# A change to a kernel

A Trainium2 kernel in raw Bass. Each change is traced through the code before it is run; then its result is given, and at the end why.

## The inputs

From the reference program:

~~~python
kernel_name = 'mk_flamingo_gated_d1_seqx_r4_84b567'
~~~

The reference program's inputs, by name, type and shape:

~~~text
x: float32 [32, 256, 256]
ctx_1024: float32 [32, 77, 256]
mask_BxS2_ik0: int32 [32, 77]
g_xattn: float32 [1]
g_ffn: float32 [1]
L0_xattn_Wq: float32 [256, 256]
L0_xattn_bq: float32 [256]
L0_xattn_Wk: float32 [256, 256]
L0_xattn_bk: float32 [256]
L0_xattn_Wv: float32 [256, 256]
L0_xattn_bv: float32 [256]
L0_xattn_Wfc: float32 [256, 256]
L0_xattn_bfc: float32 [256]
L0_ffn_gate_kernel: float32 [256, 8]
L0_ffn_w0_kernel: float32 [8, 256, 512]
L0_ffn_w1_kernel: float32 [8, 256, 512]
L0_ffn_wo_kernel: float32 [8, 512, 256]
~~~

## The kernel

This version passes the check below. Parts that the changes do not touch are left out, as marked.

~~~python
from contextlib import ExitStack
import concourse.bass as bass
from concourse import mybir
F32 = mybir.dt.float32
BF16 = mybir.dt.bfloat16
F32R = mybir.dt.float32r
I32 = mybir.dt.int32
U32 = mybir.dt.uint32
ALU = mybir.AluOpType
ACT = mybir.ActivationFunctionType
AX_X = mybir.AxisListType.X
P = 128
EPS = 1e-5
MASKED = -1e10
TOP_K = 2
ROW = 2
def flamingo_gated_layer(nc, x, ctx_in, mask, g_xattn, g_ffn, Wq, bq, Wk, bk, Wv, bv, Wfc, bfc,
                         gate_kernel, w0, w1, wo, out):
    B, S, D = x.shape
    K2 = ctx_in.shape[1]
    HD = 16
    H = D // HD
    QT = S // P
    NT = B * QT
    DC = D // P
    E, _, F = w0.shape
    FC = F // P
    scale = float(HD) ** -0.5
    assert QT == 2 and DC == 2 and B % 4 == 0
# ... lines 30 to 37 stand in the diff
    CH = -(-HK // P)
# ... lines 39 to 44 stand in the diff
    RW = D + ROW
    routed = nc.dram_tensor("routed_rows", [(E * REGION + SPARE) * P, RW], F32, kind="Internal").ap()
    x_t = x.rearrange("b (t p) d -> b p t d", p=P)
# ... lines 48 to 50 left out
    QW = 2 * F + FC // DC * D
    FR = QW // F
    assert FR == 3 and FC // DC * D == F and NQ == B // 2
    EARLY = 2 * DC
    split_w = nc.dram_tensor("split_weights", [NQ, P, 2 * QW], F32, kind="Internal").ap()
    with ExitStack() as ctx, ExitStack() as attention:
        memory = ctx
        def sb(name, shape, dt=F32):
            return memory.enter_context(nc.sbuf_tensor(name, shape, dt))
        def ps(name, shape, dt=F32):
            return ctx.enter_context(nc.psum_tensor(name, shape, dt))
        def sem(name):
            return ctx.enter_context(nc.semaphore(name))
        ident = sb("ident", [P, P])
# ... lines 65 to 69 left out
        eid = sb("eid", [P, 4], I32)
        ewt = sb("ewt", [P, 4])
# ... lines 72 to 78 stand in the diff
        gate_sb = sb("gate_sb", [P, DC, E])
        bias = sb("bias", [P, 3, DC])
        bfc_rows = sb("bfc_rows", [P, D])
        gates = sb("gates", [P, 2])
        tanhg = sb("tanhg", [P, 2])
# ... lines 84 to 94 stand in the diff
        head_lt = sb("head_lt", [P, CH, H])
        head_of = sb("head_of", [P, CH, 3])
        token_id = sb("token_id", [P, NT])
        token_i = sb("token_i", [P, NT], I32)
        expert_i = sb("expert_i", [P, 2, E], I32)
        expert_f = sb("expert_f", [P, 2, E])
        half_neg = sb("half_neg", [P, 2])
        neg_one = sb("neg_one", [P, 1])
        region0 = sb("region0", [P, E])
        pad_rows = sb("pad_rows", [P, RW])
        pad_i = sb("pad_i", [P, 1], I32)
        xb = sb("xb", [P, 2, QT, D])
        xg = sb("xg", [P, 2, QT, D])
        cb = sb("cb", [K2, 2, D])
        xn = sb("xn", [P, QT, D])
        xnT = sb("xnT", [P, DC, S])
# ... lines 111 to 122 stand in the diff
        mx = sb("mx", [P, 2, H])
        neg_mx = sb("neg_mx", [P, 2, H - S_FULL * HB])
        rden = sb("rden", [P, H])
        on = sb("on", [P, D])
# ... lines 127 to 153 left out
        base = sb("base", [P, E])
# ... lines 155 to 162 left out
        one_e = sb("one_e", [P, E])
        tend = sb("tend", [P, E])
        skip = sb("skip", [P, E])
        tile_i = sb("tile_i", [P, MOE_T], I32)
        tile_f = sb("tile_f", [P, MOE_T])
        past = sb("past", [P, MOE_T, E])
# ... lines 169 to 175 stand in the diff
        w_all = sb("w_all", [P, NQ, 2, FR, F], F32R)
        banks4 = ps("banks4", [P, 4, 512])
        psS, psK, psY = banks4[:, 0:3], banks4[:, 3], banks4[:, 3, D:2 * D]
        psT = ps("psT", [P, 512])
        psG = ps("psG", [P, 512])
        psA = ps("psA", [P, 512])
        psB = ps("psB", [P, 512])
        raw_in, const_in, mask_in, gates_in = sem("raw_in"), sem("const_in"), sem("mask_in"), sem("gates_in")
        raw_w, w_lo, w_hi, split_out, w_in = sem("raw_w"), sem("w_lo"), sem("w_hi"), sem("split_out"), sem("w_in")
        gate_in, x_in, ctx_in_s = sem("gate_in"), [sem("x_in0"), sem("x_in1")], [sem("ctx_in0"), sem("ctx_in1")]
        x1_out, pad_out, scattered = [sem("x1_out0"), sem("x1_out1")], sem("pad_out"), [sem(f"scattered{j}") for j in range(4)]
# ... lines 187 to 199 stand in the diff
        oT_ps, oT_sb, y_ps, x1_done = sem("oT_ps"), sem("oT_sb"), sem("y_ps"), sem("x1_done")
        stat2, mvar2, eps2, rstd2, xn2_done = sem("stat2"), sem("mvar2"), sem("eps2"), sem("rstd2"), sem("xn2_done")
        n2T_ps, n2T_sb, g_ps, r_ps = sem("n2T_ps"), sem("n2T_sb"), sem("g_ps"), sem("r_ps")
        l_cp, l_max, l_idx, l_idf, l_oh, l_any, gap_done = (
            sem(n) for n in ("l_cp", "l_max", "l_idx", "l_idf", "l_oh", "l_any", "gap_done"))
        egap_done, w_sum, w_rec, w_one, w_done = (sem(n) for n in ("egap_done", "w_sum", "w_rec", "w_one", "w_done"))
# ... lines 206 to 210 left out
        et_in, etT_ps, etT_hi, etT_lo, h0_ps, h1_ps = [sem("et_in0"), sem("et_in1")], sem("etT_ps"), sem("etT_hi"), sem("etT_lo"), sem("h0_ps"), sem("h1_ps")
        hs_done, hg_done, hgT_ps, hgT_hi, hgT_lo, ey_ps, ey_done, eid_done, added = (
            sem(n) for n in ("hs_done", "hg_done", "hgT_ps", "hgT_hi", "hgT_lo", "ey_ps", "ey_done", "eid_done", "added"))
        CONST_LOADS = 1 + 3 * 2
        N_IOTA = 8
# ... lines 216 to 229 stand in the diff
            for u in range(unroll):
                body(u, u, 0)
            with eng.Fori(1, turns) as it:
                for u in range(unroll):
                    body(it * unroll + u, u, it)
            for u in range(n - turns * unroll):
                body(turns * unroll + u, u, turns)
        def known(v, least):
            return not isinstance(v, int) or v >= least
        def below(v, end):
            return not isinstance(v, int) or v < end
        def after(eng, *waits):
            for done, v in waits:
                eng.wait_ge(done, v)
            if waits:
                eng.sem_inc(passed[eng.engine], 1)
        def pad_experts(eng, experts):
            eng.wait_ge(tab, 1)
            for e in experts:
                r = eng.value_load(base_i[0:1, e:e + 1], min_val=e * REGION * P, max_val=e * REGION * P + NT * P)
                eng.dma_start(routed[bass.ds(r, P), :], pad_rows[:]).then_inc(pad_out, 16)
# ... lines 251 to 271 stand in the diff
                    sp.dma_start(w_raw[:, n], rows_[bass.ds(q * P, P), :]).then_inc(raw_w, 16)
                rows_ = wo.rearrange("e k d -> (e k) d")
                src = rows_[bass.ds(q * 2 * P, 2 * P), :].rearrange("(o p) d -> p o d", o=2)
                sp.dma_start(w_raw[:, 2].rearrange("p (o d) -> p o d", o=2), src).then_inc(raw_w, 16)
            def store_piece(q):
                sp.wait_ge(w_lo, FR * (q + 1))
                dst = split_w[q] if isinstance(q, int) else split_w[bass.ds(q, 1)].rearrange("o p n -> p (o n)")
                sp.dma_start(dst, w_part[:].rearrange("p s r f -> p (s r f)").bitcast(F32)).then_inc(split_out, 16)
            def fetch_part(q, part):
                if q or part:
# ... lines 282 to 305 stand in the diff
                if early:
                    fetch_part(u * DC + 1, 0)
                    fetch_part(u * DC + 1, 1)
            batches(sp, batch)
# ... lines 310 to 324 left out
        def _(gp):
            gp.memset(ident[:], 0.0).then_inc(iota_done, 1)
            gp.wait_ge(iota_done, 1)
            gp.affine_select(out=ident[:], in_=ident[:], compare_op=ALU.not_equal, fill=1.0, base=0,
                             pattern=[[-1, P]], channel_multiplier=1).then_inc(ident_done, 1)
            gp.iota(head_i[:], [[P, CH], [-K2, H]], base=0, channel_multiplier=1).then_inc(iota_done, 1)
            gp.iota(own_i[:], [[-HD, HC]], base=0, channel_multiplier=1).then_inc(iota_done, 1)
            gp.iota(token_i[:], [[P, NT]], base=0, channel_multiplier=1).then_inc(iota_done, 1)
            gp.iota(expert_i[:], [[0, 2], [1, E]], base=0, channel_multiplier=0).then_inc(iota_done, 1)
            gp.iota(tile_i[:], [[1, MOE_T]], base=0, channel_multiplier=0).then_inc(iota_done, 1)
            gp.iota(pad_i[:], [[0, 1]], base=NT * P, channel_multiplier=1).then_inc(iota_done, 1)
            gp.memset(upper[:], 1.0).then_inc(iota_done, 1)
# ... lines 337 to 342 stand in the diff
                gp.tensor_scalar(neg1[:], mv1[:, :, 0], 0.0, -1.0, ALU.add, ALU.mult).then_inc(eps1, 1)
                if known(b, 1):
                    gp.wait_ge(xn_done, QT * b)
                gp.wait_ge(eps1, 2 * (b + 1))
# ... lines 347 to 370 stand in the diff
                gp.tensor_scalar(ve2[:], mv2[:, 1:2], EPS, 1.0, ALU.add, ALU.mult).then_inc(eps2, 1)
                gp.tensor_scalar(neg2[:], mv2[:, 0:1], 0.0, -1.0, ALU.add, ALU.mult).then_inc(eps2, 1)
# ... lines 373 to 390 left out
            def scatter(i, u4):
                after(gp, (slot_done, i + 1), (w_done, i + 1), (row_copy, i + 1), (row_id, i + 1))
                for k in range(TOP_K):
                    gp.indirect_dma_start(out=routed, out_offset=bass.IndirectOffsetOnAxis(ap=slot[:, u4, k:k + 1], axis=0),
                                          in_=rows[:, u4, k, :], in_offset=None).then_inc(scattered[u4], 16)
            def split_low(q, r):
# ... lines 397 to 416 stand in the diff
                        weigh(i - 3, (u4 - 3) % 4)
# ... lines 418 to 459 left out
        def _(act):
# ... lines 461 to 474 left out
            def ctx_evac(b):
                act.wait_ge(ctxT_ps, b + 1)
                if known(b, 1):
                    act.wait_ge(v_nat, b)
                act.copy(ctxT[:].rearrange("p c k -> p (c k)"), psK[:, 0:DC * K2]).then_inc(ctxT_sb, 1)
            def norm_1(b, u):
                act.wait_ge(rstd1, b + 1)
                if known(b, 1):
                    act.wait_ge(xT_ps, b)
                for t in range(QT):
                    act.activation(xn[:, t], xb[:, u, t], ACT.Identity, bias=shift1[:, t:t + 1], scale=rs1[:, t:t + 1]).then_inc(xn_done, 1)
# ... lines 486 to 495 stand in the diff
                if known(i, 1) and g == 0:
                    act.wait_ge(o_ps, i)
                act.copy(probT[:, c0:c1].rearrange("p c q -> p (c q)"), psT[:, 0:(c1 - c0) * P]).then_inc(t_sb, 1)
            def exp_scores(i, t):
                act.wait_ge(s_neg, i + 1)
                for j, h in enumerate(range(S_FULL * HB, H)):
                    act.activation(prob[:, t, h * K2:(h + 1) * K2], psS[:, S_FULL, j * K2:(j + 1) * K2], ACT.Exp,
                                   bias=neg_mx[:, t, j:j + 1], scale=scale).then_inc(s_heads, 1)
# ... lines 504 to 536 left out
            def v_first(b):
                act.wait_ge(v_nat, b + 1)
                act.copy(vparts[:, 0], psA[0:K2, 0:D]).then_inc(v_part, 1)
            norm_1(0, 0)
# ... lines 541 to 554 stand in the diff
                    t_evac(i, 1)
                    if known(i, 1):
# ... lines 557 to 567 stand in the diff
                        n2_evac(i - 2)
                    if t == 0 or more:
                        exp_scores(i + 1, 1 - t)
                    if known(i, 2):
                        copy_row(i - 2, (u4 - 2) % 4)
# ... lines 573 to 586 stand in the diff
            norm_2(NT - 2, 0, 2, LOOPS - 1)
# ... lines 588 to 627 left out
        @block.vector
# ... lines 629 to 639 stand in the diff
                    dve.wait_ge(rstd1, b)
                for t in range(QT):
                    dve.bn_stats(st1[:, t], xb[:, u, t]).then_inc(stat1, 1)
                after(dve, (stat1, QT * (b + 1)))
                for t in range(QT):
                    dve.bn_aggr(mv1[:, t], st1[:, t]).then_inc(mvar1, 1)
# ... lines 646 to 693 stand in the diff
            def k_split(b, part):
                dve.wait_ge(k_raw, DC * (b + 1))
                if part == 0:
                    dve.tensor_copy(kT2[:, 0], kT[:]).then_inc(k_hi, 1)
                else:
                    dve.wait_ge(k_hi, b + 1)
                    dve.tensor_tensor(kT2[:, 1], kT[:], kT2[:, 0].bitcast(F32), ALU.subtract).then_inc(k_sb, 1)
            def v_split(b, part):
                if part == 0:
                    dve.wait_ge(v_part, 3 * b + 1)
                    dve.tensor_tensor(vrest[:], psA[0:K2, 0:D], vparts[:, 0], ALU.subtract).then_inc(v_rest, 1)
                elif part == 1:
                    dve.wait_ge(v_rest, b + 1)
                    dve.tensor_copy(vparts[:, 1], vrest[:]).then_inc(v_part, 1)
                else:
                    dve.wait_ge(v_part, 3 * b + 2)
                    dve.tensor_tensor(vparts[:, 2], vrest[:], vparts[:, 1], ALU.subtract).then_inc(v_part, 1)
            def v_evac(b, u):
                dve.wait_ge(v_ps, b + 1)
                dve.tensor_tensor(vbd[:, u, :, :, 0:HD].rearrange("p c h d -> p (c h) d"),
                                  psA[:, 0:CH * 3 * HD].rearrange("p (n d) -> p n d", d=HD),
                                  head_of[:].rearrange("p c (h o) -> p (c h) o", o=1).to_broadcast([P, CH * 3, HD]), ALU.mult).then_inc(v_sb, 1)
            split = S_FULL * HB
            S_PARTS = [(psS[:, 0:S_FULL, 0:HB * K2].rearrange("p n (h k) -> p n h k", k=K2), 0, S_FULL, HB),
                       (psS[:, S_FULL:S_FULL + 1, 0:(H - split) * K2].rearrange("p n (h k) -> p n h k", k=K2), split, 1, H - split)]
            def s_largest(i, t, part):
                dve.wait_ge(s_ps, i + 1)
                sv, h0, n, k = S_PARTS[part]
# ... lines 722 to 770 left out
            def place(i, u4):
                dve.tensor_tensor(picked[:], chosen[:], pos[:].rearrange("p (o e) -> p o e", o=1).to_broadcast([P, TOP_K, E]), ALU.mult).then_inc(pick_done, 1)
                dve.wait_ge(pick_done, i + 1)
                dve.tensor_reduce(slotf[:], picked[:], AX_X, ALU.add).then_inc(slotf_done, 1)
                dve.wait_ge(slotf_done, i + 1)
                dve.tensor_copy(slot[:, u4], slotf[:]).then_inc(slot_done, 1)
                dve.wait_ge(base_done, i + 1)
# ... lines 778 to 833 stand in the diff
                        place(i - 3, (u4 - 3) % 4)
# ... lines 835 to 898 left out
        def _(pe):
            pe.wait_ge(ident_done, 2)
            pe.wait_ge(raw_in, 16 * 4)
            for n in range(4):
                for c in range(DC):
# ... lines 904 to 910 stand in the diff
                    pe.wait_ge(k_raw, DC * b)
                for c in range(DC):
                    m = pe.transpose(psK[:, c * K2:(c + 1) * K2], cb[:, u, c * P:(c + 1) * P], ident[0:K2, 0:K2])
                m.then_inc(ctxT_ps, 1)
            def keys(b):
                pe.wait_ge(ctxT_sb, b + 1)
                for a in range(2):
                    for c in range(DC):
                        m = pe.matmul(psK[:, a * K2:(a + 1) * K2], wT["wk"][:, c, a * P:(a + 1) * P], ctxT[:, c], start=(c == 0), stop=(c == DC - 1))
                m.then_inc(k_ps, 1)
            def x_T(b):
                pe.wait_ge(xn_done, QT * (b + 1))
                if known(b, 1):
                    pe.wait_ge(v_sb, b)
                for c in range(DC):
                    for t in range(QT):
                        m = pe.transpose(psA[:, c * S + t * P:c * S + (t + 1) * P], xn[:, t, c * P:(c + 1) * P], ident[:])
                m.then_inc(xT_ps, 1)
            def queries(b, a):
                pe.wait_ge(xT_sb, b + 1)
                for c in range(DC):
                    m = pe.matmul(psA[:, a * S:(a + 1) * S], wT["wq"][:, c, a * P:(a + 1) * P], xnT[:, c], start=(c == 0), stop=(c == DC - 1))
                if a == DC - 1:
                    m.then_inc(q_ps, 1)
            def values(b):
                pe.wait_ge(q_lo, DC * (b + 1))
                for c in range(DC):
                    m = pe.matmul(psA[0:K2, 0:D], ctxT[:, c], wT["wv"][:, c], start=(c == 0), stop=(c == DC - 1))
                m.then_inc(v_nat, 1)
            def flatten_values(b):
                pe.wait_ge(v_part, 3 * (b + 1))
                for j in range(CH):
                    s = P * j % K2
                    h = first_head[j]
# ... lines 945 to 965 stand in the diff
                if g == 0:
# ... lines 967 to 1008 left out
            def rank(i):
                pe.wait_ge(l_any, i + 1)
                pe.matmul(psG[:, D + E:D + 2 * E], upper[:], chosen_any[:], start=True, stop=True)
                pe.matmul(psG[:, D + 2 * E:D + 3 * E], ones[:], chosen_any[:], start=True, stop=True).then_inc(r_ps, 1)
            pe.wait_ge(wT_sb, 4)
            ctx_T(0, 0, 0)
            x_T(0)
            keys(0)
# ... lines 1017 to 1077 stand in the diff
            project(NT - 1)
            n2_T(NT - 2, 2)
# ... lines 1080 to 1093 left out
            def weight(e, c, part, run, first=0, n=F):
                at = ((c * 2 + part) * FR + run) * F + first
# ... lines 1096 to 1157 left out
def kernel(**inputs):
# ... lines 1159 to 1168 left out
    B, S, D = inputs["x"].shape
# ... lines 1170 to 1173 left out
~~~

## The check

Each version is built for the chip and then run in the instruction-level simulator with its race detector on. The run must end, and the outputs must be finite and agree with the reference within bounds. A version can fail by a data race, a semaphore race, a deadlock, NaN or inf, wrong values, a read of memory that it has not written, or a refusal by the build. The simulator fills memory that was never written with NaN and refuses most reads of bytes that still belong to an earlier tile. The race detector takes semaphore waits and drains, with what follows from them, as order. Queue order serves between TensorE's matmuls and transposes, except in the row-tile case below; on another engine it does not order a compute instruction's write after an earlier compute instruction's read, whatever the distance. It also counts as data races, when nothing orders them, two engines on one PSUM bank and 32-partition quadrant, reads included; two matmuls from different row tiles of one tiling mode into one bank and quadrant; and two Pool instructions in which different Q7 cores both read or both write the same 16 partitions, the cores being counted from each operand's start partition. A wait on an engine's compute instruction covers its earlier compute instructions. Most reads of SBUF or PSUM bytes last written under another tensor's name are refused, padding included.

## Change 1, to the kernel above

~~~diff
--- before.py
+++ after.py
@@ -30,8 +30,6 @@
     HB = 512 // K2
     HC = P // HD
     S_BANKS = [(n, h, min(HB, H - h)) for n, h in enumerate(range(0, H, HB))]
-    S_PIECES = [(n, c, max(h, c * HC), min(h + k, (c + 1) * HC)) for n, h, k in S_BANKS for c in range(DC)
-                if max(h, c * HC) < min(h + k, (c + 1) * HC)]
     S_FULL = H // HB
     assert len(S_BANKS) == 3 and S_FULL == 2
     HK = H * K2
@@ -39,6 +37,13 @@
     first_head = [min(P * c // K2, H - 3) for c in range(CH)]
     VW = HD + 1
     T_GROUPS = [(0, 4), (4, 8), (8, CH)]
+    PR = 2 * HD
+    NP = H // 2
+    PC = P // PR
+    MASK_ROW = 3 * PR
+    STACK = MASK_ROW + 1
+    STACKED = ((0, 0), (0, 1), (1, 0))
+    assert HB % 2 == 0 and PC * DC == NP and STACK <= P
     REGION = NT + 1
     MOE_T = NT * TOP_K + E - 1
     SPARE = MOE_T - NT * TOP_K
@@ -72,7 +77,9 @@
         etT = sb("etT", [P, 2, 2, DC, P], F32R)
         hgT = sb("hgT", [P, 2, FC, P], F32R)
         memory = attention
-        sb("early_weights", [P, EARLY * 2 * QW])
+        early_w = sb("early_weights", [P, EARLY * 2 * QW])
+        raw = early_w[:, 0:4 * DC * D].rearrange("p (n c d) -> p n c d", n=4, c=DC)
+        masked = early_w[0:1, 4 * DC * D:4 * DC * D + B * K2]
         w_raw = sb("w_raw", [P, FR, F])
         w_part = sb("w_part", [P, 2, FR, F], F32R)
         wT = {n: sb(f"{n}T", [P, DC, D]) for n in ("wk", "wq", "wv", "wfc")}
@@ -84,11 +91,11 @@
         upper = sb("upper", [P, P], BF16)
         ones = sb("ones", [P, P], BF16)
         valid = sb("valid", [P, B * K2], BF16)
-        masked = sb("masked", [P, B * K2], BF16)
         own_i = sb("own_i", [P, HC], I32)
         own_f = sb("own_f", [P, HC])
         own_lt = sb("own_lt", [P, HC])
         own = sb("own", [P, HC])
+        own2 = sb("own2", [P, 2])
         pick_key = sb("pick_key", [K2, 3 * K2], BF16)
         head_i = sb("head_i", [P, CH, H], I32)
         head_f = sb("head_f", [P, CH, H])
@@ -111,12 +118,12 @@
         ctxT = sb("ctxT", [P, DC, K2])
         vparts = sb("vparts", [K2, 3, D], BF16)
         vrest = sb("vrest", [K2, D])
-        qT = sb("qT", [P, 2, 2, DC, S], F32R)
+        qT = sb("qT", [P, 2, DC, S], F32R)
+        q_stack = sb("q_stack", [P, 2, NP, S], F32R)
         kT = sb("kT", [P, DC, K2])
         kT2 = sb("kT2", [P, 2, DC, K2], F32R)
-        kbd = sb("kbd", [P, 2, 2, DC, HC, K2], F32R)
-        share = sb("share", [P, P], BF16)
-        mrow = sb("mrow", [P, 2, K2], BF16)
+        kbd = sb("kbd", [P, 2, DC, 2, K2], F32R)
+        k_stack = sb("k_stack", [P, 2, NP, 2, K2], F32R)
         vbd = sb("vbd", [P, 2, CH, 3, VW])
         prob = sb("prob", [P, 2, CH * P])
         probT = sb("probT", [P, CH, P])
@@ -169,7 +176,6 @@
         texp = sb("texp", [P, MOE_T])
         texp2 = sb("texp2", [P, MOE_T])
         tblk = sb("tblk", [P, MOE_T])
-        raw = sb("raw", [P, 4, DC, D])
         mask_sb = prob[:].rearrange("p t n -> p (t n)").bitcast(I32)[:, 0:B * K2]
         attention.close()
         memory = ctx
@@ -187,13 +193,15 @@
         iota_done, ident_done, dv_const = sem("iota_done"), sem("ident_done"), sem("dv_const")
         wT_ps, wT_sb, tanh_done, valid_done = sem("wT_ps"), sem("wT_sb"), sem("tanh_done"), sem("valid_done")
         stat1, mvar1, eps1, rstd1, xn_done = sem("stat1"), sem("mvar1"), sem("eps1"), sem("rstd1"), sem("xn_done")
-        xg_done, kbd_done, mrow_done = sem("xg_done"), sem("kbd_done"), sem("mrow_done")
+        xg_done, kbd_done = sem("xg_done"), sem("kbd_done")
         ctxT_ps, ctxT_sb, xT_ps, xT_sb = sem("ctxT_ps"), sem("ctxT_sb"), sem("xT_ps"), sem("xT_sb")
         k_ps, k_sb, q_ps, q_sb, v_ps, v_sb = (sem(n) for n in ("k_ps", "k_sb", "q_ps", "q_sb", "v_ps", "v_sb"))
         q_lo, k_raw, k_hi = sem("q_lo"), sem("k_raw"), sem("k_hi")
         half_done = sem("half_done")
         neg1_done, neg2_done = sem("neg1_done"), sem("neg2_done")
         v_nat, v_part, v_rest = sem("v_nat"), sem("v_part"), sem("v_rest")
+        xr_in = [sem("xr_in0"), sem("xr_in1")]
+        q_in, k_in, ones_done = [sem("q_in0"), sem("q_in1")], [sem("k_in0"), sem("k_in1")], sem("ones_done")
         s_ps, s_max, s_sub, p_done = sem("s_ps"), sem("s_max"), sem("s_sub"), sem("p_done")
         s_neg, s_heads = sem("s_neg"), sem("s_heads")
         t_ps, t_sb, o_ps, o_rec, o_sb = sem("t_ps"), sem("t_sb"), sem("o_ps"), sem("o_rec"), sem("o_sb")
@@ -216,14 +224,16 @@
         UNR = 2
         LOOPS = B // UNR
         PEELED = 2
+        Q_LANDED = 16 * len(STACKED) * PC
+        K_LANDED = 16 * (len(STACKED) * PC + 1)
         def batches(eng, body):
             for b in range(PEELED * UNR):
                 body(b, b % UNR, b // UNR)
-            with eng.Fori(PEELED, LOOPS - 1) as it:
+            with eng.Fori(PEELED, LOOPS - PEELED) as it:
                 for u in range(UNR):
                     body(it * UNR + u, u, it)
-            for u in range(UNR):
-                body(B - UNR + u, u, LOOPS - 1)
+            for b in range(B - PEELED * UNR, B):
+                body(b, b % UNR, b // UNR)
         def tiles(eng, body, n=MOE_T, unroll=4):
             turns = n // unroll
             assert n - turns * unroll >= 2
@@ -251,21 +261,54 @@
         block = ctx.enter_context(nc.Block())
         @block.sync
         def _(sp):
-            def load_batch(b, u):
-                sp.dma_start(xb[:, u], x_t[b] if isinstance(b, int) else x_t[bass.ds(b, 1)].rearrange("o p t d -> p (o t) d")).then_inc(x_in[u], 16)
-                sp.dma_start(cb[:, u], ctx_in[b] if isinstance(b, int) else ctx_in[bass.ds(b, 1)].rearrange("o k d -> k (o d)")).then_inc(ctx_in_s[u], 16)
-            sp.dma_start(xb[:, 0], x_t[0]).then_inc(x_in[0], 16)
-            sp.dma_start(cb[:, 0], ctx_in[0]).then_inc(ctx_in_s[0], 16)
+            def rows_of(src, b, pattern):
+                return src[b] if isinstance(b, int) else src[bass.ds(b, 1)].rearrange(pattern)
+            def load_x(b, u):
+                sp.dma_start(xb[:, u], rows_of(x_t, b, "o p t d -> p (o t) d")).then_inc(x_in[u], 16)
+            def load_ctx(b, u):
+                sp.dma_start(cb[:, u], rows_of(ctx_in, b, "o k d -> k (o d)")).then_inc(ctx_in_s[u], 16)
+            def load_residual(b, u):
+                if known(b, 2):
+                    after(sp, (x1_done, QT * (b - 1)))
+                sp.dma_start(xg[:, u], rows_of(x_t, b, "o p t d -> p (o t) d")).then_inc(xr_in[u], 16)
+            def stack_keys(b, u):
+                after(sp, (kbd_done, 2 * (b + 1)))
+                if known(b, 2):
+                    after(sp, (s_ps, QT * (b - 1)))
+                for r, (_, part) in enumerate(STACKED):
+                    for j in range(PC):
+                        sp.dma_start(k_stack[r * PR:(r + 1) * PR, u, j::PC].rearrange("p c s k -> p c (s k)").bitcast(F32),
+                                     kbd[j * PR:(j + 1) * PR, part].rearrange("p c s k -> p c (s k)").bitcast(F32)).then_inc(k_in[u], 16)
+                sp.dma_start(k_stack[MASK_ROW:STACK, u].rearrange("p n s k -> p (n s) k").bitcast(F32),
+                             masked[:, bass.ds(b * K2, K2)].rearrange("p (o k) -> p o k", o=1).to_broadcast([1, H, K2])).then_inc(k_in[u], 16)
+            def stack_queries(b, u):
+                for done, want in ((q_sb, 0), (q_lo, 1)):
+                    after(sp, (done, DC * (b + 1)))
+                    for r, (part, _) in enumerate(STACKED):
+                        if part == want:
+                            for j in range(PC):
+                                sp.dma_start(q_stack[r * PR:(r + 1) * PR, u, j::PC].bitcast(F32), qT[j * PR:(j + 1) * PR, part].bitcast(F32)).then_inc(q_in[u], 16)
+            load_x(0, 0)
+            load_ctx(0, 0)
             for n, w in enumerate((Wk, Wq, Wv, Wfc)):
                 sp.dma_start(raw[:, n], w.rearrange("(c p) d -> p c d", p=P)).then_inc(raw_in, 16)
-            load_batch(1, 1)
+            load_x(1, 1)
+            load_ctx(1, 1)
             sp.dma_start(gate_sb[:], gate_kernel.rearrange("(c p) e -> p c e", p=P)).then_inc(gate_in, 16)
-            sp.wait_ge(dv_const, 1)
-            sp.dma_start(out[NT * P:NT * P + P, :], pad_rows[:, 0:D]).then_inc(pad_out, 16)
+            load_residual(0, 0)
+            after(sp, (xn_done, QT))
+            load_x(2, 0)
+            after(sp, (ctxT_ps, 1))
+            load_ctx(2, 0)
             sp.wait_ge(dv_const, 2)
-            for s in range(SPARE):
-                t0 = (E * REGION + s) * P
-                sp.dma_start(routed[t0:t0 + P, :], pad_rows[:]).then_inc(pad_out, 16)
+            stack_keys(0, 0)
+            stack_queries(0, 0)
+            after(sp, (xn_done, QT * 2))
+            load_x(3, 1)
+            after(sp, (ctxT_ps, 2))
+            load_ctx(3, 1)
+            stack_keys(1, 1)
+            stack_queries(1, 1)
             def load_piece(q):
                 for n, w in enumerate((w0, w1)):
                     rows_ = w.rearrange("e k f -> (e k) f")
@@ -282,24 +325,35 @@
                     sp.wait_ge(w_in, 16 * (2 * q + part))
                 sp.dma_start(w_all[:, q, part].rearrange("p r f -> p (r f)").bitcast(F32), split_w[q][:, part * QW:(part + 1) * QW]).then_inc(w_in, 16)
             load_piece(0)
+            sp.dma_start(out[NT * P:NT * P + P, :], pad_rows[:, 0:D]).then_inc(pad_out, 16)
+            for s in range(SPARE):
+                t0 = (E * REGION + s) * P
+                sp.dma_start(routed[t0:t0 + P, :], pad_rows[:]).then_inc(pad_out, 16)
             def store_x1(i, slot_):
                 sp.wait_ge(x1_done, i + 1)
                 dst = out[i * P:(i + 1) * P, :] if isinstance(i, int) else out[bass.ds(i * P, P), :]
                 sp.dma_start(dst, x1[:, slot_]).then_inc(x1_out[slot_], 16)
             def batch(b, u, n):
-                if below(b, B - 2):
-                    after(sp, (xn_done, QT * (b + 1)))
-                    after(sp, (xg_done, QT * (b + 1)))
-                    after(sp, (ctxT_ps, b + 1))
-                    load_batch(b + 2, u)
+                more, more2, more4 = below(b, B - 1), below(b, B - 2), below(b, B - 4)
+                if more4:
+                    after(sp, (xn_done, QT * (b + 3)))
+                    load_x(b + 4, u)
+                    after(sp, (ctxT_ps, b + 3))
+                    load_ctx(b + 4, u)
+                if more2:
+                    stack_keys(b + 2, u)
+                    stack_queries(b + 2, u)
                 if u == 0 and known(n, 1):
                     store_piece(n - 1)
                     load_piece(n)
                 early = not below(b, B - UNR)
                 if known(b, 1):
                     store_x1(b * QT - 1, 1)
+                if more:
+                    load_residual(b + 1, 1 - u)
                 if early:
                     sp.wait_ge(split_out, 16 * (LOOPS - 1))
+                    sp.wait_ge(k_in[1], K_LANDED * LOOPS)
                     fetch_part(u * DC, 0)
                     fetch_part(u * DC, 1)
                 store_x1(b * QT, 0)
@@ -337,6 +391,9 @@
             gp.wait_ge(iota_done, N_IOTA)
             gp.affine_select(out=upper[:], in_=upper[:], compare_op=ALU.is_gt, fill=0.0, base=0,
                              pattern=[[1, P]], channel_multiplier=-1).then_inc(ident_done, 1)
+            gp.wait_ge(ident_done, 2)
+            gp.memset(q_stack[MASK_ROW:STACK].bitcast(F32), 1.0).then_inc(ones_done, 1)
+            gp.wait_ge(ones_done, 1)
             def rstd_1(b):
                 after(gp, (mvar1, QT * (b + 1)))
                 gp.tensor_scalar(ve1[:], mv1[:, :, 1], EPS, 1.0, ALU.add, ALU.mult).then_inc(eps1, 1)
@@ -347,24 +404,22 @@
                 gp.tensor_tensor(rs1[:], ve1[:], half_neg[:], ALU.pow).then_inc(neg1_done, 1)
                 gp.wait_ge(neg1_done, b + 1)
                 gp.tensor_tensor(shift1[:], neg1[:], rs1[:], ALU.mult).then_inc(rstd1, 1)
-            def spread_keys(b, u):
-                after(gp, *([(s_ps, QT * (b - 1))] if known(b, 2) else []))
-                gp.tensor_copy(mrow[:, u], masked[:, bass.ds(b * K2, K2)]).then_inc(mrow_done, 1)
-                gp.wait_ge(k_sb, b + 1)
-                for a, c in ((a, c) for a in range(2) for c in range(DC)):
-                    gp.tensor_tensor(kbd[:, u, a, c], kT2[:, a, c].bitcast(F32).rearrange("p (o k) -> p o k", o=1).to_broadcast([P, HC, K2]),
-                                     own[:].rearrange("p (h o) -> p h o", o=1).to_broadcast([P, HC, K2]), ALU.mult).then_inc(kbd_done, 1)
+            def spread_keys(b, landed):
+                after(gp, (k_sb, b + 1), *landed)
+                for a in range(2):
+                    gp.tensor_tensor(kbd[:, a], kT2[:, a].bitcast(F32).rearrange("p c (o k) -> p c o k", o=1).to_broadcast([P, DC, 2, K2]),
+                                     own2[:].rearrange("p (o s l) -> p o s l", o=1, l=1).to_broadcast([P, DC, 2, K2]), ALU.mult).then_inc(kbd_done, 1)
             def residual(b, u, n):
-                gp.wait_ge(x_in[u], 16 * (n + 1))
-                if known(b, 2):
-                    gp.wait_ge(x1_done, QT * (b - 1))
+                gp.wait_ge(xr_in[u], 16 * (n + 1))
                 for t in range(QT):
-                    gp.tensor_tensor(xg[:, u, t], xb[:, u, t], bfc_rows[:], ALU.add).then_inc(xg_done, 1)
+                    gp.tensor_tensor(xg[:, u, t], xg[:, u, t], bfc_rows[:], ALU.add).then_inc(xg_done, 1)
             gp.wait_ge(half_done, 1)
             rstd_1(0)
             rstd_1(1)
             gp.wait_ge(dv_const, 2)
-            spread_keys(0, 0)
+            spread_keys(0, [])
+            rstd_1(2)
+            spread_keys(1, [(k_in[0], K_LANDED)])
             residual(0, 0, 0)
             def rstd_2(i):
                 after(gp, (mvar2, i + 1))
@@ -397,20 +452,20 @@
                 after(gp, (w_hi, FR * q + r + 1))
                 gp.tensor_tensor(w_part[:, 1, r], w_raw[:, r], w_part[:, 0, r].bitcast(F32), ALU.subtract).then_inc(w_lo, 1)
             def batch(b, u, n):
-                more, more2 = below(b, B - 1), below(b, B - 2)
+                more, more2, more3 = below(b, B - 1), below(b, B - 2), below(b, B - 3)
                 for t in range(QT):
                     i = b * QT + t
                     u4 = u * QT + t
-                    if t == 0 and more:
-                        spread_keys(b + 1, 1 - u)
+                    if t == 0 and more2:
+                        spread_keys(b + 2, [(k_in[1 - u], K_LANDED * (n + u + 1))])
                     if known(i, 4):
                         scatter(i - 4, u4)
                     if t == 0 and known(i, 1):
                         rstd_2(i - 1)
                     if t == 1 and more:
                         residual(b + 1, 1 - u, n + u)
-                    if t == 0 and more2:
-                        rstd_1(b + 2)
+                    if t == 0 and more3:
+                        rstd_1(b + 3)
                     if known(i, 2):
                         number_rows(i - 2, (u4 - 2) % 4)
                     if known(i, 3):
@@ -486,10 +541,12 @@
             def x_evac(b):
                 act.wait_ge(xT_ps, b + 1)
                 act.copy(xnT[:].rearrange("p c s -> p (c s)"), psA[:]).then_inc(xT_sb, 1)
-            def q_evac(b, u):
+            def q_evac(b, landed):
                 act.wait_ge(q_ps, b + 1)
+                for done, v in landed:
+                    act.wait_ge(done, v)
                 for a in range(DC):
-                    act.activation(qT[:, u, 0, a], psA[:, a * S:(a + 1) * S], ACT.Identity, bias=bias[:, 0, a:a + 1]).then_inc(q_sb, 1)
+                    act.activation(qT[:, 0, a], psA[:, a * S:(a + 1) * S], ACT.Identity, bias=bias[:, 0, a:a + 1]).then_inc(q_sb, 1)
             def t_evac(i, g):
                 c0, c1 = T_GROUPS[g]
                 act.wait_ge(t_ps, 3 * i + g + 1)
@@ -541,14 +598,19 @@
             ctx_evac(0)
             x_evac(0)
             norm_1(1, 1)
-            q_evac(0, 0)
+            q_evac(0, [])
             v_first(0)
             ctx_evac(1)
+            x_evac(1)
+            norm_1(2, 0)
+            q_evac(1, [(q_in[0], Q_LANDED)])
             exp_scores(0, 0)
-            x_evac(1)
+            v_first(1)
+            ctx_evac(2)
             t_evac(0, 0)
+            x_evac(2)
             def batch(b, u, n):
-                more, more2 = below(b, B - 1), below(b, B - 2)
+                more, more2, more3 = below(b, B - 1), below(b, B - 2), below(b, B - 3)
                 for t in range(QT):
                     i = b * QT + t
                     u4 = u * QT + t
@@ -557,11 +619,11 @@
                         o_evac(i - 1)
                     if known(i, 2):
                         norm_2(i - 2, t, (u4 - 2) % 4, n if u4 >= 2 else n - 1)
-                    if t == 0 and more:
-                        q_evac(b + 1, 1 - u)
+                    if t == 0 and more2:
+                        q_evac(b + 2, [(q_in[1 - u], Q_LANDED * (n + u + 1))])
                     t_evac(i, 2)
-                    if t == 1 and more2:
-                        norm_1(b + 2, u)
+                    if t == 1 and more3:
+                        norm_1(b + 3, 1 - u)
                     if known(i, 3):
                         exp_gap(i - 3)
                     if known(i, 2):
@@ -573,14 +635,14 @@
                         l_evac(i - 2)
                     if u4 >= 4 - FR:
                         split_high(n, u4 - (4 - FR))
-                    if t == 1 and more2:
-                        x_evac(b + 2)
-                    if t == 0 and more:
-                        v_first(b + 1)
+                    if t == 1 and more3:
+                        x_evac(b + 3)
+                    if t == 0 and more2:
+                        v_first(b + 2)
                     if t == 0 or more:
                         t_evac(i + 1, 0)
-                    if t == 0 and more2:
-                        ctx_evac(b + 2)
+                    if t == 0 and more3:
+                        ctx_evac(b + 3)
             batches(act, batch)
             o_evac(NT - 1)
             exp_gap(NT - 3)
@@ -629,11 +691,14 @@
         def _(dve):
             dve.memset(half_neg[:], -0.5).then_inc(half_done, 1)
             dve.memset(pad_rows[:, 0:D], 0.0).then_inc(dv_const, 1)
-            dve.memset(pad_rows[:, D + 1:D + 2], 0.0).then_inc(valid_done, 1)
-            dve.memset(neg_one[:], -1.0).then_inc(valid_done, 1)
-            dve.memset(ones[:], 1.0).then_inc(valid_done, 1)
-            dve.memset(share[:], 1.0 / P).then_inc(valid_done, 1)
-            dve.memset(one_e[:], 1.0).then_inc(valid_done, 1)
+            made = [0]
+            def const(m):
+                m.then_inc(valid_done, 1)
+                made[0] += 1
+            const(dve.memset(pad_rows[:, D + 1:D + 2], 0.0))
+            const(dve.memset(neg_one[:], -1.0))
+            const(dve.memset(ones[:], 1.0))
+            const(dve.memset(one_e[:], 1.0))
             def stats_1(b, u, n):
                 dve.wait_ge(x_in[u], 16 * (n + 1))
                 if known(b, 1):
@@ -646,48 +711,49 @@
             stats_1(0, 0, 0)
             stats_1(1, 1, 0)
             dve.wait_ge(iota_done, N_IOTA)
-            dve.tensor_copy(pad_rows[:, D:D + 1], pad_i[:]).then_inc(valid_done, 1)
-            dve.tensor_copy(token_id[:], token_i[:]).then_inc(valid_done, 1)
-            dve.tensor_copy(expert_f[:], expert_i[:]).then_inc(valid_done, 1)
-            dve.tensor_copy(tile_f[:], tile_i[:]).then_inc(valid_done, 1)
-            dve.tensor_copy(head_f[:], head_i[:]).then_inc(valid_done, 1)
-            dve.tensor_copy(own_f[:], own_i[:]).then_inc(valid_done, 1)
-            dve.wait_ge(valid_done, 11)
-            dve.tensor_scalar(head_lt[:], head_f[:], K2 - 0.5, None, ALU.is_lt).then_inc(valid_done, 1)
-            dve.tensor_scalar(own_lt[:], own_f[:], HD - 0.5, None, ALU.is_lt).then_inc(valid_done, 1)
-            dve.tensor_scalar(region0[:], expert_f[:, 0], float(REGION * P), None, ALU.mult).then_inc(valid_done, 1)
-            dve.tensor_scalar(base[:], expert_f[:, 0], float(REGION * P), None, ALU.mult).then_inc(valid_done, 1)
-            dve.wait_ge(valid_done, 15)
-            dve.scalar_tensor_tensor(out=own[:], in0=own_f[:], scalar=-0.5, in1=own_lt[:], op0=ALU.is_gt, op1=ALU.mult).then_inc(valid_done, 1)
-            dve.scalar_tensor_tensor(out=head_f[:], in0=head_f[:], scalar=-0.5, in1=head_lt[:], op0=ALU.is_gt, op1=ALU.mult).then_inc(valid_done, 1)
-            dve.wait_ge(valid_done, 17)
+            const(dve.tensor_copy(pad_rows[:, D:D + 1], pad_i[:]))
+            const(dve.tensor_copy(token_id[:], token_i[:]))
+            const(dve.tensor_copy(expert_f[:], expert_i[:]))
+            const(dve.tensor_copy(tile_f[:], tile_i[:]))
+            const(dve.tensor_copy(head_f[:], head_i[:]))
+            const(dve.tensor_copy(own_f[:], own_i[:]))
+            dve.wait_ge(valid_done, made[0])
+            const(dve.tensor_scalar(head_lt[:], head_f[:], K2 - 0.5, None, ALU.is_lt))
+            const(dve.tensor_scalar(own_lt[:], own_f[:], HD - 0.5, None, ALU.is_lt))
+            const(dve.tensor_scalar(region0[:], expert_f[:, 0], float(REGION * P), None, ALU.mult))
+            const(dve.tensor_scalar(base[:], expert_f[:, 0], float(REGION * P), None, ALU.mult))
+            dve.wait_ge(valid_done, made[0])
+            const(dve.scalar_tensor_tensor(out=own[:], in0=own_f[:], scalar=-0.5, in1=own_lt[:], op0=ALU.is_gt, op1=ALU.mult))
+            const(dve.scalar_tensor_tensor(out=head_f[:], in0=head_f[:], scalar=-0.5, in1=head_lt[:], op0=ALU.is_gt, op1=ALU.mult))
+            dve.wait_ge(valid_done, made[0])
+            const(dve.tensor_reduce(own2[:], own[:].rearrange("p (j s) -> p s j", s=2), AX_X, ALU.add))
             for c in range(CH):
-                dve.tensor_copy(head_of[:, c], head_f[:, c, first_head[c]:first_head[c] + 3]).then_inc(valid_done, 1)
-            dve.wait_ge(valid_done, 17 + CH)
+                const(dve.tensor_copy(head_of[:, c], head_f[:, c, first_head[c]:first_head[c] + 3]))
+            dve.wait_ge(valid_done, made[0])
             for u in range(2):
-                dve.tensor_copy(vbd[:, u, :, :, HD], head_of[:]).then_inc(valid_done, 1)
+                const(dve.tensor_copy(vbd[:, u, :, :, HD], head_of[:]))
             dve.wait_ge(mask_in, 16)
-            dve.tensor_scalar(valid[:], mask_sb, 0, None, ALU.not_equal).then_inc(valid_done, 1)
-            dve.tensor_scalar(masked[:], mask_sb, 0, MASKED / scale, ALU.is_equal, ALU.mult).then_inc(valid_done, 1)
+            const(dve.tensor_scalar(valid[:], mask_sb, 0, None, ALU.not_equal))
+            const(dve.tensor_scalar(masked, mask_sb[0:1], 0, MASKED / scale, ALU.is_equal, ALU.mult))
             dve.wait_ge(const_in, 16 * CONST_LOADS)
             dve.wait_ge(tanh_done, 1)
-            dve.tensor_scalar(bfc_rows[:], bfc_rows[:], tanhg[:, 0:1], None, ALU.mult).then_inc(valid_done, 1)
-            dve.wait_ge(valid_done, 22 + CH)
-            dve.memset(prob[:, :, HK:CH * P], 0.0).then_inc(valid_done, 1)
+            const(dve.tensor_scalar(bfc_rows[:], bfc_rows[:], tanhg[:, 0:1], None, ALU.mult))
+            dve.wait_ge(valid_done, made[0])
+            const(dve.memset(prob[:, :, HK:CH * P], 0.0))
             dve.wait_ge(ident_done, 2)
-            dve.tensor_copy(pick_key[:].rearrange("p (o k) -> p o k", o=3), ident[0:K2, 0:K2].rearrange("p (o k) -> p o k", o=1).to_broadcast([K2, 3, K2])).then_inc(valid_done, 1)
-            dve.wait_ge(valid_done, 24 + CH)
+            const(dve.tensor_copy(pick_key[:].rearrange("p (o k) -> p o k", o=3), ident[0:K2, 0:K2].rearrange("p (o k) -> p o k", o=1).to_broadcast([K2, 3, K2])))
+            dve.wait_ge(valid_done, made[0])
             dve.engine_nop().then_inc(dv_const, 1)
             def biased_low(dst, ps_part, bias_part, high):
                 return dve.scalar_tensor_tensor(out=dst, in0=ps_part, scalar=bias_part, in1=high.bitcast(F32), op0=ALU.add, op1=ALU.subtract)
-            def q_low(b, u):
+            def q_low(b):
                 dve.wait_ge(q_sb, DC * (b + 1))
                 for a in range(DC):
-                    biased_low(qT[:, u, 1, a], psA[:, a * S:(a + 1) * S], bias[:, 0, a:a + 1], qT[:, u, 0, a]).then_inc(q_lo, 1)
+                    biased_low(qT[:, 1, a], psA[:, a * S:(a + 1) * S], bias[:, 0, a:a + 1], qT[:, 0, a]).then_inc(q_lo, 1)
             def k_evac(b):
                 dve.wait_ge(k_ps, b + 1)
                 if known(b, 1):
-                    dve.wait_ge(kbd_done, 2 * DC * b)
+                    dve.wait_ge(kbd_done, 2 * b)
                 for a in range(DC):
                     dve.scalar_tensor_tensor(out=kT[:, a], in0=psK[:, a * K2:(a + 1) * K2], scalar=bias[:, 1, a:a + 1],
                                              in1=valid[:, bass.ds(b * K2, K2)], op0=ALU.add, op1=ALU.mult).then_inc(k_raw, 1)
@@ -778,56 +844,62 @@
             k_evac(0)
             k_split(0, 0)
             k_split(0, 1)
-            q_low(0, 0)
+            q_low(0)
             for part in range(3):
                 v_split(0, part)
             v_evac(0, 0)
+            k_evac(1)
+            k_split(1, 0)
+            k_split(1, 1)
+            stats_1(2, 0, 1)
+            q_low(1)
             for part in range(2):
                 s_largest(0, 0, part)
             s_negate(0, 0)
             s_shift(0, 0)
-            k_evac(1)
-            k_split(1, 0)
-            k_split(1, 1)
+            for part in range(3):
+                v_split(1, part)
+            v_evac(1, 1)
             def batch(b, u, n):
-                more, more2 = below(b, B - 1), below(b, B - 2)
+                more, more2, more3 = below(b, B - 1), below(b, B - 2), below(b, B - 3)
                 for t in range(QT):
                     i = b * QT + t
                     u4 = u * QT + t
-                    keys = t == 0 and known(b, 1) and more
+                    keys = t == 0 and more2
+                    vals = t == 1 and more2
                     softmax = t == 0 or more
                     placed = known(i, 3)
                     if keys:
-                        k_evac(b + 1)
-                    if t == 1 and more:
-                        v_split(b + 1, 0)
+                        k_evac(b + 2)
+                    if vals:
+                        v_split(b + 2, 0)
                     if softmax:
                         s_largest(i + 1, 1 - t, 0)
                     if keys:
-                        k_split(b + 1, 0)
+                        k_split(b + 2, 0)
                     if placed:
                         free_rows(i - 3, 0)
                     if softmax:
                         s_largest(i + 1, 1 - t, 1)
                     if keys:
-                        k_split(b + 1, 1)
+                        k_split(b + 2, 1)
                     if placed:
                         free_rows(i - 3, 1)
-                    if t == 1 and more:
-                        v_split(b + 1, 1)
+                    if vals:
+                        v_split(b + 2, 1)
                     if softmax:
                         s_negate(i + 1, 1 - t)
-                    if t == 1 and more:
-                        v_split(b + 1, 2)
+                    if vals:
+                        v_split(b + 2, 2)
                     if softmax:
                         s_shift(i + 1, 1 - t)
-                    if t == 0 and more:
-                        q_low(b + 1, 1 - u)
-                    if t == 0 and more2:
-                        stats_1(b + 2, u, n + 1)
+                    if keys:
+                        q_low(b + 2)
+                    if t == 0 and more3:
+                        stats_1(b + 3, 1 - u, n + u + 1)
                     o_norm(i)
-                    if t == 1 and more:
-                        v_evac(b + 1, 1 - u)
+                    if vals:
+                        v_evac(b + 2, u)
                     if known(i, 1):
                         residual_1(i - 1, u if t else 1 - u, 1 - t, b if t else b - 1)
                     if known(i, 3):
@@ -904,7 +976,7 @@
                     for o in range(DC):
                         m = pe.transpose(banks4[:, n, (c * DC + o) * P:(c * DC + o + 1) * P], raw[:, n, o, c * P:(c + 1) * P], ident[:])
                 m.then_inc(wT_ps, 1)
-            PARTS = ((0, 0), (0, 1), (1, 0))
+            PARTS = STACKED
             def ctx_T(b, u, n):
                 pe.wait_ge(ctx_in_s[u], 16 * (n + 1))
                 if known(b, 1):
@@ -945,21 +1017,16 @@
                     for n in range(3):
                         m = pe.matmul(psA[:, j * 3 * HD:(j + 1) * 3 * HD], pick_key[:, s:s + P], vparts[:, n, h * HD:(h + 3) * HD], start=(n == 0), stop=(n == 2))
                 m.then_inc(v_ps, 1)
-            def scores(i, u, t, b):
-                pe.wait_ge(q_lo, DC * (b + 1))
-                pe.wait_ge(kbd_done, 2 * DC * (b + 1))
-                pe.wait_ge(mrow_done, b + 1)
+            def scores(i, u, t, n):
+                pe.wait_ge(q_in[u], Q_LANDED * (n + 1))
+                pe.wait_ge(k_in[u], K_LANDED * (n + 1))
                 if known(i, 1):
                     pe.wait_ge(s_sub, i)
                     pe.wait_ge(s_heads, (H - S_FULL * HB) * i)
-                for n, h, k in S_BANKS:
-                    pe.matmul(psS[:, n, 0:k * K2], share[:], mrow[:, u].rearrange("p (o k) -> p o k", o=1).to_broadcast([P, k, K2]),
-                              start=True, stop=False, skip_group_check=True)
-                for (q_part, k_part), (n, c, h0, h1) in ((part, piece) for part in PARTS for piece in S_PIECES):
-                    first = S_BANKS[n][1]
-                    m = pe.matmul(psS[:, n, (h0 - first) * K2:(h1 - first) * K2], qT[:, u, q_part, c, t * P:(t + 1) * P],
-                                  kbd[:, u, k_part, c, h0 - c * HC:h1 - c * HC].rearrange("p h k -> p (h k)"),
-                                  start=False, stop=True, skip_group_check=True)
+                for j in range(NP):
+                    bank, at = 2 * j // HB, 2 * j % HB * K2
+                    m = pe.matmul(psS[:, bank, at:at + 2 * K2], q_stack[0:STACK, u, j, t * P:(t + 1) * P],
+                                  k_stack[0:STACK, u, j].rearrange("p s k -> p (s k)"), start=True, stop=True)
                 m.then_inc(s_ps, 1)
             def prob_T(i, t, g):
                 c0, c1 = T_GROUPS[g]
@@ -1017,61 +1084,67 @@
             queries(0, 0)
             queries(0, 1)
             values(0)
+            ctx_T(1, 1, 0)
             pe.wait_ge(dv_const, 2)
             pe.wait_ge(gate_in, 16)
+            pe.wait_ge(ones_done, 1)
             flatten_values(0)
-            ctx_T(1, 1, 0)
-            scores(0, 0, 0, 0)
             keys(1)
             x_T(1)
+            queries(1, 0)
+            queries(1, 1)
+            scores(0, 0, 0, 0)
+            values(1)
+            ctx_T(2, 0, 1)
+            flatten_values(1)
             prob_T(0, 0, 0)
+            keys(2)
+            x_T(2)
             scores(1, 0, 1, 0)
             def batch(b, u, n):
-                more, more2 = below(b, B - 1), below(b, B - 2)
+                more, more2, more3 = below(b, B - 1), below(b, B - 2), below(b, B - 3)
                 for t in range(QT):
                     i = b * QT + t
                     u4 = u * QT + t
                     prob_T(i, t, 1)
-                    if t == 0 and more:
-                        queries(b + 1, 0)
-                    if t == 0:
-                        if more:
-                            pe.wait_ge(k_raw, DC * (b + 2))
-                    elif more2:
-                        pe.wait_ge(ctxT_sb, b + 3)
+                    if t == 0 and more2:
+                        queries(b + 2, 0)
+                        pe.wait_ge(k_raw, DC * (b + 3))
+                    if t == 1 and more3:
+                        pe.wait_ge(ctxT_sb, b + 4)
                     if known(i, 1):
                         o_T(i - 1)
                     if known(i, 3):
                         rank(i - 3)
-                    if t == 0 and more:
-                        queries(b + 1, 1)
+                    if t == 0 and more2:
+                        queries(b + 2, 1)
                     attend(i, u, b, 0)
                     prob_T(i, t, 2)
                     attend(i, u, b, 1)
                     attend(i, u, b, 2)
                     if known(i, 2):
                         n2_T(i - 2, (u4 - 2) % 4)
-                    if t == 1 and more:
-                        flatten_values(b + 1)
+                    if t == 1 and more2:
+                        flatten_values(b + 2)
                     if known(i, 1):
                         project(i - 1)
                     if known(i, 2):
                         gate(i - 2)
-                    if t == 1 and more2:
-                        x_T(b + 2)
-                    if t == 0 and more:
-                        values(b + 1)
+                    if t == 1 and more3:
+                        x_T(b + 3)
+                    if t == 0 and more2:
+                        values(b + 2)
                     if t == 0 or more:
                         prob_T(i + 1, 1 - t, 0)
                     if more:
-                        scores(i + 2, 1 - u, t, b + 1)
-                    if more2:
+                        scores(i + 2, 1 - u, t, n + u)
+                    if more3:
                         if known(i, 1):
                             pe.wait_ge(x1_done, i)
                         if t == 0:
-                            ctx_T(b + 2, u, n + 1)
+                            ctx_T(b + 3, 1 - u, n + u + 1)
                         else:
-                            keys(b + 2)
+                            keys(b + 3)
             batches(pe, batch)
             o_T(NT - 1)
             rank(NT - 3)
~~~

### Trace

1. Hunks in order.
- `S_PIECES` removed; `PR=32`, `NP`, `PC=4`, `MASK_ROW=96`, `STACK=97`, `STACKED` added.
- `raw` and `masked` become views of `early_w`; `masked` is now F32 on one partition.
- `own2`, `q_stack`, `k_stack` added; `qT` and `kbd` lose their batch slot; `share` and `mrow` removed.
- Semaphores `xr_in`, `q_in`, `k_in`, `ones_done` added; `mrow_done` removed.
- `Q_LANDED=192`, `K_LANDED=208`; `batches` peels four batches at the end.
- SP: separate loads, `load_residual` into `xg`, `stack_keys`, `stack_queries`, pad stores moved, new `k_in[1]` wait before `fetch_part`.
- Pool: memset of `q_stack[96:97]`; `spread_keys` uses `own2`; `residual` works in place on `xg`; lookahead one batch deeper.
- ACT: `q_evac` waits on `q_in`; longer prologue; b+2/b+3 lookahead.
- DVE: counted constants, `own2`, `masked`, `kbd_done` at `2 * b`, deeper prologue and loop.
- PE: `scores` becomes one matmul per head pair; prologue and loop reordered.

2. Shapes. `DC == 2` gives D=256, H=16, NP=8, HC=8, and `PC * DC == NP` holds. Three banks with `S_FULL == 2` need HB of 6 or 7, and the new assert needs it even. For K2=77, HB=6: pair j lands at bank `2j // 6`, column `(2j % 6)*77`, width 154, ending at 462 ≤ 512. Pairs 6 and 7 fill bank 2, four heads, matching `H - split`.

3. Values. Pair j = c*4+jj takes partitions 32jj..32jj+31 of chunk c, which are heads 2j and 2j+1. `own2[p,s]` sums `own[p,(j s)]` over j, selecting head parity. Rows 0-95 give hi·hi, hi·lo and lo·hi, and row 96 gives 1 × mask. Each column range gets one `start=True, stop=True` matmul. The Trainium skill's "PSUM — Partial Sum Buffer" states that such a start clears bits and leaves data, so neighbouring pairs survive. The arithmetic holds.

4. Are the DMAs sharing `q_in`/`k_in` waited on at a partial count? All waits are multiples of the full 192 or 208. The next batch on slot u is b+2. `stack_keys(b+2)` waits `s_ps ≥ QT*(b+1)`, which follows PE's waits for batch b. Pool's `spread_keys(b+2)` waits `k_in[1-u]` at `n+u+1`, the count for batch b+1: b=0 gives `k_in[1]` 208, b=1 gives `k_in[0]` 416. The next increments on that semaphore come from `stack_keys(b+3)`, behind `kbd_done`, behind that wait. ACT's `q_in[1-u]` wait is likewise ahead of `q_sb` for b+3. The counts are unambiguous.

5. Single-slot `qT` and `kbd`. `q_evac(b+2)` waits for batch b+1's stack DMAs, and `q_low` follows through `q_sb`. `kbd` is rewritten after `landed`. `kT2` is rewritten after `kbd_done ≥ 2*b`, two increments per batch. `q_stack[u]` is overwritten after the `s_ps` wait in `stack_keys` on the same SP stream; batches 0 and 1 have no earlier reader. These write-after-read cases close.

6. `xb` reuse. `load_x(2,0)` waits `xn_done ≥ 2`; `stats_1(0)` precedes through `rstd1`. Pool no longer reads `xb`. In the loop, `load_x(b+4,u)` waits `xn_done ≥ QT*(b+3)`, the norm of b+2 in slot u. `stats_1(b+3,1-u,n+u+1)` at b=0 waits `x_in[1] ≥ 32`, batch 3. The slots and counts agree.

7. `xg`. `load_residual(b)` waits `x1_done ≥ QT*(b-1)`, the wait Pool held before. Pool waits `xr_in[u]` and adds in place; `bfc_rows` is ordered by `dv_const ≥ 2`. The `xg_done` count per batch is unchanged.

8. `vbd` slot. `v_evac(b+2,u)` now runs at t=1 of batch b and writes `vbd[:, u]`, which `attend(2b+1,u,b,·)` reads in that same step. It waits `v_ps ≥ b+3` from `flatten_values(b+2)`, placed after `attend(i,u,b,2)` on PE. A wait on a PE instruction covers the earlier ones, so the hazard closes.

9. PE prologue, `psK`. `ctx_T(1,1,0)` waits `k_raw ≥ 2`, so `k_evac(0)` has read the bank. `keys(1)` waits `ctxT_sb ≥ 2`. `ctx_evac(1)` waits `v_nat ≥ 1`. `ctx_T(2)` waits `k_raw ≥ 4`, `keys(2)` waits `ctxT_sb ≥ 3`. In the loop, `psY` shares bank 3, and the waits `k_raw ≥ DC*(b+3)` and `ctxT_sb ≥ b+4` are the old ones shifted by one. The old `wT_ps` use of `banks4` is covered by `wT_sb ≥ 4`.

10. `psA`. The chain is `x_T(1)` after `v_sb ≥ 1`, `queries(1)` after `xT_sb`, `values(1)` after `q_lo ≥ 4`, `flatten_values(1)` after `v_part ≥ 6`, `x_T(2)` after `v_sb ≥ 2`. `v_split` part 0 waits `v_part ≥ 3b+1` after ACT's read. No two engines overlap on the bank.

11. Deadlock in the prologue? `q_evac(1)` needs `q_in[0] ≥ 192`, so SP must pass `xn_done ≥ 2`, `ctxT_ps ≥ 1`, `dv_const ≥ 2`, `kbd_done ≥ 2`, `q_lo ≥ 2`, all reachable. `norm_1(2,0)` needs `rstd_1(2)`, which needs `stats_1(2)`; DVE first needs `k_evac(1)`, which needs `keys(1)` and `kbd_done ≥ 2`, both earlier. `spread_keys(1)` follows `rstd_1(2)`, which waits `xn_done ≥ 4` from `norm_1(1)`. PE `scores(0)` needs only batch-0 stacks.

12. Deadlock in the loop? SP batch b first waits `xn_done ≥ QT*(b+3)` (norm of b+2, done a batch earlier), then `kbd_done` for b+2 and `s_ps ≥ 2b+2`. It then waits `q_lo` for b+2 at t=0 of batch b, before `store_x1(2b-1)`. The x1 slot's next writer is `residual_1(2b+1)` in batch b+1, so the delay closes no cycle. `load_residual(b+1)` waits `x1_done ≥ 2b`, reached at t=0 of batch b; Pool needs it at t=1. `store_piece(n-1)` waits on the previous turn's `w_lo`. ACT's `split_high(n,0)` at u4=1 needs `load_piece(n)`, issued after `stack_queries(b+2)`, whose inputs come from u4=0. `load_piece(0)` follows `stack_queries(1)`, satisfied in the prologue. No cycle appears.

13. Last trips. `more4` needs b=B-4 as an int, which the four-batch tail supplies. `stack_keys(B-1)` is issued at b=B-3, and `k_in[1]` ends at `K_LANDED*LOOPS`. `fetch_part` overwrites the bytes of `masked` only after that wait; the `k_in[0]` total was waited on by PE and reaches SP through `x1_done`. `raw` was consumed at `wT_sb`. `masked` ends at column 2048+B*K2, inside `EARLY*2*QW`, and is written under `early_weights` before `dv_const ≥ 2`.

14. Build. SBUF grows by `q_stack` 16384 B and `k_stack` 9856 B, less `raw` 8192, `qT` 4096, `kbd` 17248 and `masked`, a net shrink. The memset starts at partition 96. The stack DMAs bitcast both sides to F32, so no cast is asked of the SP queue. `q_stack` and `k_stack` reach the matmul as F32R after F32-typed writes, 97 rows deep with 154 even columns; the Trainium skill does not say whether the builder objects. The added dynamic slices on SP cost registers, uncountable from the printed lines. The bodies of `attend`, `project`, `o_T` and `residual_1` are left out.

15. Weighing. No printed line shows a race, cycle or wrong index. The riskiest new access is `v_evac(b+2,u)` overwriting `vbd[:, u]`, closed by `dve.wait_ge(v_ps, b + 1)`. The remaining risk is a build refusal over F32R operands or registers. The forecast is a pass.

Verdict before the run: it passes the check (chance of passing: 62 in 100).

### Result

The version passed the check. It also gave the right result on a Trainium2 chip.

## Why change 1 passed

A near version failed with a data race:

~~~text
RaceCondition: Serialization hazard (Pool instruction with Q7 core 6 writing SBUF partitions 96-111 then Pool instruction with Q7 core 0 writing SBUF partitions 96-111): the earlier instruction is Pool instruction #15 and engine Pool is only synchronized with Pool instructions through #14 when the current instruction issues; two Q7 cores both reading, or both writing, the same 16 SBUF partitions at the same time can corrupt data and hang the Pool engine (seen on trn2 hardware). Make the Pool engine wait for the earlier instruction's completion before it issues the current one.
Earlier instruction:
[cut]
~~~

From that version to this one:

~~~diff
--- before.py
+++ after.py
@@ -273,5 +273,7 @@
                 sp.dma_start(xg[:, u], rows_of(x_t, b, "o p t d -> p (o t) d")).then_inc(xr_in[u], 16)
             def stack_keys(b, u):
-                after(sp, (kbd_done, 2 * (b + 1)), *([(s_ps, QT * (b - 1))] if known(b, 2) else []))
+                after(sp, (kbd_done, 2 * (b + 1)))
+                if known(b, 2):
+                    after(sp, (s_ps, QT * (b - 1)))
                 for r, (_, part) in enumerate(STACKED):
                     for j in range(PC):
@@ -282,5 +284,5 @@
             def stack_queries(b, u):
                 for done, want in ((q_sb, 0), (q_lo, 1)):
-                    after(sp, (done, DC * (b + 1)), *([(s_ps, QT * (b - 1))] if known(b, 2) else []))
+                    after(sp, (done, DC * (b + 1)))
                     for r, (part, _) in enumerate(STACKED):
                         if part == want:
@@ -390,5 +392,7 @@
             gp.affine_select(out=upper[:], in_=upper[:], compare_op=ALU.is_gt, fill=0.0, base=0,
                              pattern=[[1, P]], channel_multiplier=-1).then_inc(ident_done, 1)
+            gp.wait_ge(ident_done, 2)
             gp.memset(q_stack[MASK_ROW:STACK].bitcast(F32), 1.0).then_inc(ones_done, 1)
+            gp.wait_ge(ones_done, 1)
             def rstd_1(b):
                 after(gp, (mvar1, QT * (b + 1)))
~~~

The exposed place was the added Pool instruction `gp.memset(q_stack[MASK_ROW:STACK].bitcast(F32), 1.0)`. `MASK_ROW = 3 * PR` is 96, so its operand starts at partition 96. The check counts Q7 cores from each operand's start partition, which makes core 0 the writer of partitions 96-111. In Pool instructions starting at partition 0, those partitions fall to core 6 (6 × 16 = 96). The deciding rule is the check's: two unordered Pool instructions in which different cores write the same 16 partitions are a race, even on different tensors. The Trainium skill's "GPSIMD Engine Reference" says consecutive Pool instructions are no barrier between cores. On trn2 this has been seen to corrupt data and hang the engine, as the message says; the near version was not run on a chip.

The near version had no wait around the memset, and its message names core 6, then core 0, writing 96-111. The earlier instruction is likely the `affine_select` on `upper`. `gp.wait_ge(ident_done, 2)` closes this: both increments of `ident_done` come from Pool's two `affine_select` instructions, so the memset issues after the second completes. `gp.wait_ge(ones_done, 1)` guards the other side, where `rstd_1` writes `ve1` through core 6; its removal alone was not run. The printed Pool instructions of the earlier passing kernel start at partition 0, so no such pair arose there.

The trace in hindsight. The counts in steps 4 to 14 recount correctly (192, 208, 416; 16384 B and 9856 B) and carried the forecast. The risk that the near version exposes went unexamined: step 14 noted "The memset starts at partition 96" as a build matter, never looked at its Pool neighbours, and never credited the `ident_done` and `ones_done` waits. Step 15 ranked `vbd` riskiest instead. Steps 8, 9 and 12 leaned on the left-out bodies of `attend`, `residual_1` and `split_high`. The result settles the doubts over F32R operands written as F32 and over SP registers.

To carry over. When a change adds a Pool instruction whose operand starts at a partition other than 0, work out which Q7 core serves those 16 partitions in it and in the Pool instructions before and after it. Check for a completion wait on both sides, even where the tensors differ.
